# Gated attention with cached context, then top-two expert mixing and shared expert

A Trainium2 kernel in raw Bass, and a series of changes to it. Each change is traced through the code, then its result is given.

The kernel runs 2048 tokens in four chunks of 512 through a normalisation, query, key and value products, attention over cached and new keys, a gated residual and a second normalisation with router logits. In most products each float32 operand is split into a high and a low part, and three of the four partial products are summed in PSUM. After the chunks, tokens are routed to two of eight experts, scattered to expert slots in DRAM, passed tile by tile through a software-pipelined expert loop, and joined with a shared expert. Every engine has its own instruction stream; eight fixed PSUM banks and a few SBUF regions are shared between engines. Counting semaphores, mostly compared with multiples of the chunk number plus a step, order all reads and writes between engines.

## The inputs

The reference program's inputs, by name, type and shape:

~~~text
x: float32 [32, 64, 256]
ctx_2048: float32 [32, 64, 256]
mask_BxSx4224_bf0: bool [32, 64, 528]
g_xattn: float32 [1]
g_ffn: float32 [1]
L0_xattn_wq: float32 [256, 256]
L0_xattn_wk: float32 [256, 256]
L0_xattn_wv: float32 [256, 256]
L0_xattn_wo: float32 [256, 256]
L0_ffn_gate_w: float32 [8, 256]
L0_ffn_expert_fc1: float32 [8, 176, 256]
L0_ffn_expert_fc2: float32 [8, 176, 256]
L0_ffn_expert_proj: float32 [8, 256, 176]
L0_ffn_shared_fc1: float32 [704, 256]
L0_ffn_shared_fc2: float32 [704, 256]
L0_ffn_shared_proj: float32 [256, 704]
L0_ffn_shared_gate_w: float32 [1, 256]
~~~

## The kernel

This version passes the check below. Parts that the changes do not touch are left out, as marked.

~~~python
from contextlib import ExitStack
import concourse.bass as bass
from concourse import mybir
P = 128
N_TOK, D = 2048, 256
KD = D // P
SEQ = 64
CH = 512
N_CH = N_TOK // CH
TPC = CH // P
N_T = N_TOK // P
N_E, TOP = 8, 2
F_E = 176
FH = F_E // 2
F_S = 704
S_FULL = F_S // P
S_REST = F_S - S_FULL * P
S_BLK = S_FULL + 1
EPS = 1e-5
SLOT_TILES = (N_TOK * TOP + N_E * (P - 1)) // P
SLOTS = SLOT_TILES * P
WA_W = 4 * KD * D
SFC_BLKS = 2 * S_FULL + 1
SFC_W = KD * SFC_BLKS * P
SW_W = SFC_W + S_BLK * D
SW_PIECE = SW_W // N_CH
EFC_W = N_E * KD * 2 * F_E
EPJ_W = N_E * 2 * D
E_PER_CH = 5
E_PIECES = 2 * E_PER_CH
E_PIECE = 973
EW_W = E_PIECES * E_PIECE
assert EW_W >= EFC_W + EPJ_W and SW_PIECE * N_CH == SW_W
C_ID = 0
C_TILE = C_ID + P
C_HALF = C_TILE + SLOT_TILES * N_E
C_EPS = C_HALF + TPC
C_W = C_EPS + TPC
R_IOTA, R_THR, R_SCAN = 0, N_E * N_T, 2 * N_E * N_T
R_W = 3 * N_E * N_T
F32 = mybir.dt.float32
F32R = mybir.dt.float32r
BF16 = mybir.dt.bfloat16
U32 = mybir.dt.uint32
I32 = mybir.dt.int32
ALU = mybir.AluOpType
ACT = mybir.ActivationFunctionType
AX_X = mybir.AxisListType.X
ds = bass.ds
THREE = ((0, 0), (0, 1), (1, 0))
def ring(base, j, depth=2):
    return base + max(0, j - depth + 1)
def build(nc, x, ctx_t, ctx_v, wa, sw, ew, rw, gates, consts, rconsts, tri, out):
    with ExitStack() as stack:
        def sb(name, shape, dt):
            return stack.enter_context(nc.sbuf_tensor(name, shape, dt))
        def sem(name):
            return stack.enter_context(nc.semaphore(name))
        x2_d = nc.dram_tensor("x2_d", [N_CH, P, TPC, D], F32, kind="Internal").ap()
        z_d = nc.dram_tensor("z_d", [N_T, P, D], F32, kind="Internal").ap()
        xs_d = nc.dram_tensor("xs_d", [SLOTS, D], F32, kind="Internal").ap()
        ys_d = nc.dram_tensor("ys_d", [SLOTS, D], F32, kind="Internal").ap()
        out_t = out.rearrange("(t p) d -> t p d", p=P)
        zs_d = z_d.rearrange("(c j) p d -> c p j d", j=TPC)
        EW = [sb(f"ew_{s}", [P, EW_W], F32R) for s in ("hi", "lo")]
        SW = [sb(f"sw_{s}", [P, SW_W], F32R) for s in ("hi", "lo")]
        XT = [sb(f"xt_{s}", [P, N_CH, KD, CH], F32R) for s in ("hi", "lo")]
        SH = [sb(f"sh_{s}", [P, 2, CH], F32R) for s in ("hi", "lo")]
        WA = [e[:, 0:WA_W].rearrange("p (w k n) -> p w k n", w=4, k=KD) for e in EW]
        KC = [e[:, 2048:4096].rearrange("p (m j n) -> p m j n", m=KD, j=TPC) for e in EW]
        QT = [e[:, 4096:5120].rearrange("p (m n) -> p m n", m=KD) for e in EW]
        XNT = [e[:, 5120:6144].rearrange("p (k n) -> p k n", k=KD) for e in EW]
        OT = [e[:, 6144:6656].rearrange("p (r m n) -> p r m n", r=2, m=KD) for e in EW]
        EFC = [e[:, 0:EFC_W] for e in EW]
        EPJ = [e[0:FH, EFC_W:EFC_W + EPJ_W] for e in EW]
        SFC = [s[:, 0:SFC_W].rearrange("p (k b n) -> p k b n", k=KD, b=SFC_BLKS) for s in SW]
        SPJ = [s[:, SFC_W:SW_W].rearrange("p (b n) -> p b n", b=S_BLK) for s in SW]
        EXT = [t[:, 0, :, :].rearrange("p k (r n) -> p r k n", r=4) for t in XT]
        EHT = [t[:, 1, :, :].rearrange("p k (r n) -> p r k n", r=4) for t in XT]
        XN = sb("xn2_all", [P, N_T, D], F32)
        ST = sb("weight_stage", [P, 2, 1024], F32)
        STF = ST[:].rearrange("p r n -> p (r n)")[:, 0:SW_PIECE]
        WK = sb("work", [P, 7168], F32)
        C = sb("consts_sb", [P, C_W], F32)
        TRI = sb("tri_sb", [P, 2 * P], BF16)
        RW = sb("router_w", [P, KD, N_E + 1], F32)
        G = sb("gates_sb", [P, 2], F32)
        TG = sb("tanh_gates", [P, 2], F32)
        XA = WK[:, 0:1024].rearrange("p (j n) -> p j n", j=TPC)
        XB = WK[:, 1024:2048].rearrange("p (j n) -> p j n", j=TPC)
        CR = WK[:, 2048:3072].rearrange("p (k n) -> p k n", k=KD)
        V = WK[:, 3072:5120].rearrange("p (j b n) -> p j b n", j=TPC, b=2)
        X2N = WK[:, 5120:6144].rearrange("p (j n) -> p j n", j=TPC)
        XTF = WK[:, 6144:6656].rearrange("p (k n) -> p k n", k=KD)
        PR = WK[:, 6656:6912].rearrange("p (r n) -> p r n", r=2)
        PT = WK[:, 6912:7168].rearrange("p (r n) -> p r n", r=2)
        STH = WK[:, 0:1024].rearrange("p (r n) -> p r n", r=2)
        SU = WK[:, 1024:2048].rearrange("p (r n) -> p r n", r=2)
        SHF = WK[:, 2048:3072].rearrange("p (r n) -> p r n", r=2)
        SX2 = WK[:, 3072:4096].rearrange("p (j n) -> p j n", j=TPC)
        EX = WK[:, 4096:5120].rearrange("p (r n) -> p r n", r=4)
        ETH = WK[:, 5120:5472].rearrange("p (r n) -> p r n", r=2)
        EU = WK[:, 5472:5824].rearrange("p (r n) -> p r n", r=2)
        EH = WK[:, 5824:6176].rearrange("p (r n) -> p r n", r=2)
        EY = WK[:, 6176:6688].rearrange("p (r n) -> p r n", r=2)
        rt = WK[:, 5120:5888].rearrange("p (i n) -> p i n", i=6)
        M = WK[:, 5888:6144].rearrange("p (i n) -> p i n", i=TOP)
        ECMP = WK[0:1, 6144:6144 + SLOT_TILES * N_E]
        V8 = WK[:, 6464:6592].rearrange("p (t e) -> p t e", e=N_E)
        I8 = WK[:, 6592:6720].bitcast(U32).rearrange("p (t e) -> p t e", e=N_E)
        RC = WK[:, 6720:6720 + R_W]
# ... lines 112 to 121 left out
        LG = sb("logits", [P, N_T, N_E + 1], F32)
        rsm = sb("route_small", [P, 8, N_T], F32)
        fence = sb("fence", [1, 1], F32)
        MB = sb("pair_mask_bf", [P, N_E * N_T], BF16)
        POS = sb("slot_of_pair", [P, TOP, N_T], U32)
        WP = sb("weight_of_pair", [P, TOP, N_T], F32)
        GS = sb("shared_gate", [P, N_T], F32)
        EIDF = sb("expert_of_tile_f", [1, SLOT_TILES + 1], F32)
        EID = sb("expert_of_tile", [1, SLOT_TILES + 1], I32)
        B = [stack.enter_context(nc.psum_tensor(f"bank{i}", [P, 512], F32)) for i in range(8)]
# ... lines 132 to 160 left out
        LAST = N_CH - 1
        E_LOOP0, E_LOOP_N, E_UNROLL = 3, (SLOT_TILES - 4) // 4, 4
        E_LOOP1 = E_LOOP0 + E_LOOP_N * E_UNROLL
        E_STEPS = SLOT_TILES + 2
        def e_steps(eng, step):
            for s in range(0, E_LOOP0):
                step(s, s % 4)
            with eng.Fori(0, E_LOOP_N) as it:
                for k in range(E_UNROLL):
                    step(it * E_UNROLL + (E_LOOP0 + k), (E_LOOP0 + k) % 4)
            for s in range(E_LOOP1, E_STEPS):
                step(s, s % 4)
        def live(s, back):
            return not isinstance(s, int) or 0 <= s - back < SLOT_TILES
        def at_least(eng, semaphore, n):
            if not isinstance(n, int) or n > 0:
                eng.wait_ge(semaphore, n)
        @block.sync
        def _(sp):
            sp.dma_start(C[:], consts).then_inc(d_const, 16)
            sp.dma_start(XA, x[0]).then_inc(d_x, 16)
            for i in range(2):
                sp.dma_start(ST[:, i, :], wa[:, i * 1024:(i + 1) * 1024]).then_inc(d_wa[i], 16)
            sp.dma_start(CR, ctx_t[0]).then_inc(d_ct, 16)
            sp.dma_start(G[:], gates).then_inc(d_const, 16)
            sp.dma_start(RW[:], rw).then_inc(d_const, 16)
            sp.dma_start(TRI[:], tri).then_inc(d_const, 16)
            def load_cached_values(c):
                sp.dma_start(V[SEQ:P, :, 0, :], ctx_v[c, 0]).then_inc(d_cv, 16)
                sp.dma_start(V[0:SEQ, :, 1, :], ctx_v[c, 1]).then_inc(d_cv, 16)
            load_cached_values(0)
            sp.dma_start(XB, x[0]).then_inc(d_xb, 16)
            sp.wait_ge(zeroed, 1)
            sp.dma_start(xs_d.rearrange("(n p) d -> p n d", p=P),
                         SH[0][:, 0:1, 0:D].bitcast(F32).broadcast_to([P, SLOT_TILES, D])).then_inc(d_zero, 16)
            def chunk(c, more):
                if more is None:
                    sp.wait_ge(wa_hi, 2)
                    sp.wait_ge(wa_lo, 2)
                else:
                    sp.wait_ge(sw_hi, c)
                    sp.wait_ge(sw_lo, c)
                sp.dma_start(STF, sw[:, ds(c * SW_PIECE, SW_PIECE)]).then_inc(d_sw, 16)
                if more is not False:
                    sp.wait_ge(p_xt, 2 * c + 2)
                    sp.dma_start(XA, x[c + 1]).then_inc(d_x, 16)
                    sp.wait_ge(a_ct, c + 1)
                    sp.wait_ge(g_ct, c + 1)
                    sp.dma_start(CR, ctx_t[c + 1]).then_inc(d_ct, 16)
                    sp.wait_ge(p_av, 4 * c + 4)
                    load_cached_values(c + 1)
                sp.wait_ge(v_x2, 4 * c + 4)
                sp.dma_start(x2_d[c], XB).then_inc(d_x2, 16)
                sp.wait_ge(v_xn2, 4 * c + 4)
                sp.dma_start(XN[:, ds(c * TPC, TPC), :], X2N).then_inc(d_xn, 16)
                if more is not False:
                    sp.wait_ge(d_x2, 16 * c + 16)
                    sp.wait_ge(v_st2, 4 * c + 4)
                    sp.dma_start(XB, x[c + 1]).then_inc(d_xb, 16)
            chunk(0, None)
            with sp.Fori(1, LAST) as c:
                chunk(c, True)
            chunk(LAST, False)
            sp.wait_ge(p_av, 4 * N_CH)
            sp.dma_start(RC, rconsts).then_inc(d_rc, 16)
            sp.wait_ge(sw_hi, N_CH)
            sp.wait_ge(sw_lo, N_CH)
            def s_chunk(s, pieces):
                sp.wait_ge(d_x2, 16 * N_CH)
                sp.wait_ge(d_xn, 16 * N_CH)
                sp.wait_ge(p_av, 4 * N_CH)
                at_least(sp, d_z, 16 * s)
                sp.dma_start(SX2, x2_d[s]).then_inc(d_sx2, 16)
                for k in range(pieces):
                    n = s * E_PER_CH + k
                    if k >= 2:
                        sp.wait_ge(ew_hi, n - 1)
                        sp.wait_ge(ew_lo, n - 1)
                    else:
                        sp.wait_ge(ew_hi, s * E_PER_CH)
                        sp.wait_ge(ew_lo, s * E_PER_CH)
                    sp.dma_start(ST[:, k % 2, 0:E_PIECE], ew[:, ds(n * E_PIECE, E_PIECE)]).then_inc(d_ew[k % 2], 16)
                sp.wait_ge(v_z, 4 * s + 4)
                sp.dma_start(zs_d[s], SX2).then_inc(d_z, 16)
            with sp.Fori(0, 2) as s:
                s_chunk(s, E_PER_CH)
            sp.wait_ge(d_sc, 16 * TOP * N_T)
            for i in range(4):
                sp.dma_start(EX[:, i, :], xs_d[i * P:(i + 1) * P, :]).then_inc(d_ex[i], 16)
            def e_step(s, u):
                if live(s, -4) and (not isinstance(s, int) or s + 4 < SLOT_TILES):
                    sp.wait_ge(e_xx, s + 1)
                    sp.dma_start(EX[:, u, :], xs_d[ds((s + 4) * P, P), :]).then_inc(d_ex[u], 16)
                if live(s, 2):
                    sp.wait_ge(e_y, s - 1)
                    sp.dma_start(ys_d[ds((s - 2) * P, P), :], EY[:, u % 2, :]).then_inc(d_ey[u % 2], 16)
            for s in range(0, E_LOOP0):
                e_step(s, s % 4)
            with sp.Fori(0, E_LOOP_N) as it:
                for k in range(E_UNROLL):
                    s = it * E_UNROLL + (E_LOOP0 + k)
                    e_step(s, (E_LOOP0 + k) % 4)
            for s in range(E_LOOP1, E_STEPS):
                e_step(s, s % 4)
            def load_z(t0, n):
                for i in range(n):
                    sp.dma_start(Z[:, i, :], z_d[t0 + i]).then_inc(d_zl[i], 16)
            def store_out(t0, n):
                for i in range(n):
                    sp.wait_ge(v_c2, t0 + i + 1)
                    sp.dma_start(out_t[t0 + i], Z[:, i, :]).then_inc(d_out, 16)
            s_chunk(2, 0)
            sp.wait_ge(d_z, 16 * 3)
            load_z(0, 4)
            sp.wait_ge(d_sx2, 48)
            sp.dma_start(SX2, x2_d[3]).then_inc(d_sx2, 16)
            with sp.Fori(0, 2) as q:
                store_out(q * 4, 4)
                sp.wait_ge(d_out, 16 * 4 * q + 64)
                load_z(q * 4 + 4, 4)
            store_out(8, 4)
            sp.wait_ge(v_z, 16)
            sp.dma_start(zs_d[3], SX2).then_inc(d_z, 16)
# ... lines 284 to 289 left out
        def _(pe):
            def chain(dst, pairs):
                for n, (a, b) in enumerate(pairs):
                    last = nc.tensor.matmul(dst, a, b, start=(n == 0), stop=(n == len(pairs) - 1))
                return last
            def transposed(src, bank0, c, p, done):
                for j in (2 * p, 2 * p + 1):
                    for k in range(KD):
                        o = k * 2 * P + (j % 2) * P
                        last = nc.tensor.transpose(bank0[:, o:o + P], src[:, j, k * P:(k + 1) * P], ident)
                last.then_inc(done, 1)
            pe.wait_ge(d_const, 64)
            pe.wait_ge(wa_hi, 2)
            pe.wait_ge(wa_lo, 2)
            def values(c, j):
                pe.wait_ge(a_v, ring(4 * c, j))
                if j < 2:
                    pe.wait_ge(v_qk, 4 * c + 3 + j)
                last = chain(B[2 + j % 2][:, 0:D],
                             [(XNT[a][:, k, j * P:(j + 1) * P], WA[b][:, 2, k, :]) for k in range(KD) for a, b in THREE])
                last.then_inc(p_v, 1)
# ... lines 311 to 315 left out
            def probs_t(c, j):
                pe.wait_ge(a_exp, 4 * c + j + 1)
                pe.wait_ge(v_pt, ring(4 * c, j))
                nc.tensor.transpose(B[j % 2][:, 0:P], PR[:, j % 2, :], ident).then_inc(p_pt, 1)
            def attend(c, j):
                pe.wait_ge(v_pt, 4 * c + j + 1)
                pe.wait_ge(a_v, 4 * c + j + 1)
                if j == 0:
                    pe.wait_ge(d_cv, 32 * c + 32)
                pe.wait_ge(v_ot, 4 * c + j)
                if j == 0:
                    pe.wait_ge(v_lg, c)
                for m in range(KD):
                    for b in range(2):
                        o = m * P + b * SEQ
                        last = nc.tensor.matmul(B[6][:, o:o + SEQ], V[:, j, b, m * P:(m + 1) * P],
                                                PT[:, j % 2, b * SEQ:(b + 1) * SEQ], start=True, stop=True)
                last.then_inc(p_av, 1)
            def project(c, j):
                pe.wait_ge(a_ot, 4 * c + j + 1)
                pe.wait_ge(v_ot, 4 * c + j + 1)
                pe.wait_ge(v_x2, 4 * c + j)
                last = chain(B[7][:, 0:D],
                             [(OT[a][:, j % 2, k, :], WA[b][:, 3, k, :]) for k in range(KD) for a, b in THREE])
                last.then_inc(p_wo, 1)
            with pe.Fori(0, N_CH) as c:
                pe.wait_ge(a_x2t, 2 * c)
                pe.wait_ge(v_x2t, 2 * c)
                for p in range(2):
                    pe.wait_ge(v_xn, 4 * c + 2 * p + 2)
                    transposed(XA, B[p], c, p, p_xt)
                pe.wait_ge(a_xt, 2 * c + 2)
                pe.wait_ge(v_xt, 2 * c + 2)
                for i in range(4):
                    pe.wait_ge(a_v, 4 * c)
                    pe.wait_ge(v_qk, ring(4 * c, i))
                    w, m = i // 2, i % 2
                    last = chain(B[2 + i % 2][:],
                                 [(WA[a][:, w, k, m * P:(m + 1) * P], XNT[b][:, k, :]) for k in range(KD) for a, b in THREE])
                    last.then_inc(p_qk, 1)
                values(c, 0)
                pe.wait_ge(a_qk, 4 * c + 4)
                pe.wait_ge(v_qk, 4 * c + 4)
                pe.wait_ge(a_ct, c + 1)
                pe.wait_ge(g_ct, c + 1)
                scores(c, 0)
                values(c, 1)
# ... lines 363 to 377 left out
                project(c, 2)
                project(c, 3)
                pe.wait_ge(v_pt, 4 * c + 4)
                for p in range(2):
                    pe.wait_ge(v_xn2, 4 * c + 2 * p + 2)
                    transposed(X2N, B[p], c, p, p_x2t)
                pe.wait_ge(v_ot, 4 * c + 4)
                for p in range(2):
                    pe.wait_ge(a_x2f, 2 * c + p + 1)
                    for j in (2 * p, 2 * p + 1):
                        last = chain(B[6][:, j * 16:j * 16 + N_E + 1],
                                     [(XTF[:, k, (j % 2) * P:(j % 2 + 1) * P], RW[:, k, :]) for k in range(KD)])
                    last.then_inc(p_rt, 1)
            def route():
                pe.wait_ge(v_r, R_MASK)
                nc.tensor.matmul(B[5][:, 0:P], TRI[:, 0:P], MB[:], start=True, stop=True)
                nc.tensor.matmul(B[5][:, P:2 * P], TRI[:, P:2 * P], MB[:], start=True, stop=True).then_inc(p_r, 1)
            def fc(s, j):
                pe.wait_ge(v_h, ring(6 * s, j))
                if j < S_FULL:
                    for i in range(2):
# ... lines 399 to 406 left out
            def s_at(s):
                return ds(s, 1)
# ... lines 409 to 418 left out
            def s_chunk(s, early=False):
                if early:
                    pe.wait_ge(a_x2t, 2 * N_CH)
                    pe.wait_ge(v_x2t, 2 * N_CH)
                    pe.wait_ge(v_lg, N_CH)
                    pe.wait_ge(sw_hi, N_CH)
                    pe.wait_ge(sw_lo, N_CH)
                fc(s, 0)
                fc(s, 1)
                pe.wait_ge(v_z, 4 * s)
                for j in range(2, S_BLK):
                    pj(s, j - 2)
                    fc(s, j)
                pj(s, S_BLK - 2)
                pj(s, S_BLK - 1)
            pe.wait_ge(a_x2t, 2 * N_CH)
            pe.wait_ge(v_x2t, 2 * N_CH)
            pe.wait_ge(v_x2, 4 * N_CH)
            pe.wait_ge(sw_hi, N_CH)
            pe.wait_ge(sw_lo, N_CH)
            route()
            pe.wait_ge(v_pos, 1)
            with pe.Fori(0, 2) as s:
                s_chunk(s)
            pe.wait_ge(v_z, 8)
            pe.wait_ge(v_h, 12)
            pe.wait_ge(ew_hi, E_PIECES)
            pe.wait_ge(ew_lo, E_PIECES)
            def xx(s_first, s, u, visit):
                w = (u + 2) % 4
                pe.wait_ge(d_ex[w], visit)
                at_least(pe, e_xh, s_first - 1)
                at_least(pe, e_xl, s_first - 1)
                for k in range(KD):
                    last = nc.tensor.transpose(B[w % 2][:, k * P:(k + 1) * P], EX[:, w, k * P:(k + 1) * P], ident)
                last.then_inc(e_xx, 1)
            def expert(n):
                return pe.value_load(EID[0:1, ds(n, 1)], min_val=0, max_val=N_E - 1)
            def e_step(s, u, visit):
                if live(s, 0):
                    e = expert(s)
                    pe.wait_ge(e_xh, s + 1)
                    pe.wait_ge(e_xl, s + 1)
                    at_least(pe, e_h, s - 1)
                    last = chain(B[2 + u % 2][:, 0:2 * F_E],
                                 [(EXT[a][:, u % 2, k, :], EFC[b][:, ds(e * (KD * 2 * F_E) + k * 2 * F_E, 2 * F_E)])
                                  for k in range(KD) for a, b in THREE])
                    last.then_inc(e_fc, 1)
                if live(s, 1):
                    pe.wait_ge(e_h, s)
                    at_least(pe, e_hh, s - 2)
                    at_least(pe, e_hl, s - 2)
                    v = (u + 1) % 2
                    for m in range(2):
                        last = nc.tensor.transpose(B[4 + v][0:FH, m * P:(m + 1) * P],
                                                   EH[:, v, m * FH:(m + 1) * FH], ident)
                    last.then_inc(e_hx, 1)
                if live(s, 2):
                    e = expert(s - 2)
                    pe.wait_ge(e_hh, s - 1)
                    pe.wait_ge(e_hl, s - 1)
                    at_least(pe, e_y, s - 3)
                    last = chain(B[6 + u % 2][:, 0:D],
                                 [(EHT[a][0:FH, u % 2, m, :], EPJ[b][:, ds(e * (2 * D) + m * D, D)])
                                  for m in range(2) for a, b in THREE])
                    last.then_inc(e_pj, 1)
                if live(s, -2):
                    xx(s + 2, s, u, visit)
            pe.wait_ge(v_eid, 1)
            xx(0, -2, 2, 16)
            xx(1, -1, 3, 16)
            for s in range(0, E_LOOP0):
                e_step(s, s % 4, 16 * ((s + 2) // 4) + 16)
            with pe.Fori(0, E_LOOP_N) as it:
                for k in range(E_UNROLL):
                    e_step(it * E_UNROLL + (E_LOOP0 + k), (E_LOOP0 + k) % 4, it * 16 + 16 * ((E_LOOP0 + k + 2) // 4) + 16)
            for s in range(E_LOOP1, E_STEPS):
                e_step(s, s % 4, 16 * ((s + 2) // 4) + 16)
            pe.wait_ge(e_y, SLOT_TILES)
            for s in (2, 3):
                s_chunk(s)
        @block.scalar
        def _(act):
            def copy(dst, src, scale=1.0):
                return nc.scalar.activation(dst, src, ACT.Copy, scale=scale)
            for i in range(2):
                act.wait_ge(d_wa[i], 16)
                copy(EW[0][:, i * 1024:(i + 1) * 1024], ST[:, i, :]).then_inc(wa_hi, 1)
            act.wait_ge(d_const, 64)
            nc.scalar.activation(TG[:], G[:], ACT.Tanh).then_inc(tanh_g, 1)
            def v_evac(c, j):
                act.wait_ge(p_v, 4 * c + j + 1)
                act.wait_ge(p_av, 4 * c)
                copy(V[0:SEQ, j, 0, :], B[2 + j % 2][0:SEQ, 0:D])
                copy(V[SEQ:P, j, 1, :], B[2 + j % 2][SEQ:P, 0:D]).then_inc(a_v, 1)
            def exps(c, j):
                act.wait_ge(v_mx, 4 * c + j + 1)
                act.wait_ge(p_pt, ring(4 * c, j))
                if j == 0:
                    act.wait_ge(v_x2, 4 * c)
                for b in range(2):
                    r = slice(b * SEQ, (b + 1) * SEQ)
                    last = nc.scalar.activation(PR[r, j % 2, :], B[4 + j % 2][r, b * P:(b + 1) * P],
                                                ACT.Exp, bias=nmx[r, j % 2:j % 2 + 1], accum_out=den[r, j:j + 1])
                last.then_inc(a_exp, 1)
            def o_hi(c, j):
                act.wait_ge(p_av, 4 * c + j + 1)
                act.wait_ge(p_wo, ring(4 * c, j))
                copy(OT[0][:, j % 2, :, :], B[6][:, 0:D].rearrange("p (m n) -> p m n", m=KD))\
                    .then_inc(a_ot, 1)
            with act.Fori(0, N_CH) as c:
                act.wait_ge(d_ct, 16 * c + 16)
                act.wait_ge(p_sc, 4 * c)
                copy(KC[0][:, :, :, SEQ:SEQ + P], CR[:].rearrange("p k (j n) -> p k j n", j=TPC)).then_inc(a_ct, 1)
                act.wait_ge(p_v, 4 * c)
                act.wait_ge(p_qk, 4 * c)
                for p in range(2):
                    act.wait_ge(p_xt, 2 * c + p + 1)
                    copy(XNT[0][:, :, p * 2 * P:(p + 1) * 2 * P], B[p][:].rearrange("p (k n) -> p k n", k=KD)).then_inc(a_xt, 1)
                for i in range(4):
                    act.wait_ge(p_qk, 4 * c + i + 1)
                    if i < 2:
                        copy(QT[0][:, i, :], B[2 + i % 2][:], scale=D ** -0.5).then_inc(a_qk, 1)
                    else:
                        copy(new_keys(KC[0], i - 2), halves(B[2 + i % 2])).then_inc(a_qk, 1)
                v_evac(c, 0)
                act.wait_ge(d_sw, 16 * c + 16)
                copy(SW[0][:, ds(c * SW_PIECE, SW_PIECE)], STF).then_inc(sw_hi, 1)
                v_evac(c, 1)
                exps(c, 0)
# ... lines 549 to 557 left out
                for p in range(2):
                    act.wait_ge(p_x2t, 2 * c + p + 1)
                    act.wait_ge(p_rt, 2 * c + p)
                    src = B[p][:].rearrange("p (k n) -> p k n", k=KD)
                    copy(XTF[:], src).then_inc(a_x2f, 1)
                    copy(XT[0][:, ds(c, 1), :, p * 2 * P:(p + 1) * 2 * P].rearrange("p o k n -> p (o k) n"), src)\
                        .then_inc(a_x2t, 1)
# ... lines 565 to 567 left out
            def s_block(s, j, piece):
                rows = P if j < S_FULL else S_REST
                act.wait_ge(p_fc, 6 * s + j + 1)
                act.wait_ge(v_u, ring(6 * s, j))
                nc.scalar.activation(STH[0:rows, j % 2, :], B[2 * (j % 2)][0:rows, :], ACT.Tanh, scale=0.5).then_inc(a_th, 1)
                if piece:
                    n = s * E_PER_CH + j
                    act.wait_ge(d_ew[j % 2], s * (16 * ((E_PER_CH + 1 - j % 2) // 2)) + 16 * (j // 2) + 16)
                    copy(EW[0][:, ds(n * E_PIECE, E_PIECE)], ST[:, j % 2, 0:E_PIECE]).then_inc(ew_hi, 1)
                act.wait_ge(v_h, 6 * s + j + 1)
                act.wait_ge(p_pj, ring(6 * s, j))
                copy(SH[0][0:rows, j % 2, :], SHF[0:rows, j % 2, :]).then_inc(a_hh, 1)
            act.wait_ge(d_x2, 16 * N_CH)
            act.wait_ge(d_zero, 16)
            act.wait_ge(p_wo, 4 * N_CH)
            with act.Fori(0, 2) as s:
                for j in range(S_BLK):
                    s_block(s, j, j < E_PER_CH)
            def e_step(s, u):
                if live(s, -2):
                    w = (u + 2) % 2
                    act.wait_ge(e_xx, s + 3)
                    at_least(act, e_fc, s + 1)
                    copy(EXT[0][:, w, :, :], B[w][:, 0:D].rearrange("p (k n) -> p k n", k=KD)).then_inc(e_xh, 1)
                if live(s, 0):
                    act.wait_ge(e_fc, s + 1)
                    at_least(act, e_u, s - 1)
                    nc.scalar.activation(ETH[:, u % 2, :], B[2 + u % 2][:, 0:F_E], ACT.Tanh, scale=0.5).then_inc(e_th, 1)
                if live(s, 1):
                    v = (u + 1) % 2
                    act.wait_ge(e_hx, s)
                    at_least(act, e_pj, s - 2)
                    copy(EHT[0][0:FH, v, :, :], B[4 + v][0:FH, 0:D].rearrange("p (m n) -> p m n", m=2)).then_inc(e_hh, 1)
                if live(s, 2):
                    act.wait_ge(e_pj, s - 1)
                    if isinstance(s, int):
                        at_least(act, d_ey[u % 2], 16 * ((s - 2) // 2))
                    else:
                        act.wait_ge(d_ey[u % 2], (s - 2 - u % 2) * 8)
                    copy(EY[:, u % 2, :], B[6 + u % 2][:, 0:D]).then_inc(e_y, 1)
            act.wait_ge(p_fc, 12)
            act.wait_ge(p_rt, 2 * N_CH)
# ... lines 610 to 616 left out
        def _(dve):
            def sub(dst, src, hi):
                return nc.vector.tensor_tensor(dst, src, hi.bitcast(F32), ALU.subtract)
            def ln1_stats(c):
                dve.wait_ge(d_x, c * 16 + 16)
                for j in range(TPC):
                    last = nc.vector.bn_stats(st1[:, j, :], XA[:, j, :])
                last.then_inc(v_st1, 1)
                dve.wait_ge(v_st1, c + 1)
                nc.vector.memset(fence[0:1, 0:1], 0.0)
                for j in range(TPC):
                    last = nc.vector.bn_aggr(mv1[:, j, :], st1[:, j, :])
                last.then_inc(v_mv1, 1)
            def ln1_apply(c):
                dve.wait_ge(g_rs1, c + 1)
                for j in range(TPC):
                    nc.vector.tensor_scalar(XA[:, j, :], XA[:, j, :], mv1[:, j, 0:1], rs1[:, j:j + 1],
                                            ALU.subtract, ALU.mult).then_inc(v_xn, 1)
            def row_max(c, j):
                dve.wait_ge(p_sc, 4 * c + j + 1)
                for b in range(2):
                    r = slice(b * SEQ, (b + 1) * SEQ)
                    last = nc.vector.reduce_max(nmx[r, j % 2:j % 2 + 1],
                                                B[4 + j % 2][r, b * P:(b + 1) * P], AX_X, negate=True)
                last.then_inc(v_mx, 1)
            def probs_out(c, j):
                dve.wait_ge(p_pt, 4 * c + j + 1)
                dve.wait_ge(p_av, ring(4 * c, j))
                nc.vector.tensor_copy(PT[:, j % 2, :], B[j % 2][:, 0:P]).then_inc(v_pt, 1)
            def o_lo(c, j):
                dve.wait_ge(a_ot, 4 * c + j + 1)
                dve.wait_ge(p_wo, ring(4 * c, j))
                sub(OT[1][:, j % 2, :, :], B[6][:, 0:D].rearrange("p (m n) -> p m n", m=KD),
                    OT[0][:, j % 2, :, :]).then_inc(v_ot, 1)
            def residual(c, j):
                nc.vector.reciprocal(rden[:, j, 0:1], den[:, j:j + 1]).then_inc(v_rd, 1)
                dve.wait_ge(v_rd, 8 * c + 2 * j + 1)
                nc.vector.tensor_tensor(rden[:, j, 1:2], rden[:, j, 0:1], TG[:, 0:1], ALU.mult).then_inc(v_rd, 1)
                dve.wait_ge(v_rd, 8 * c + 2 * j + 2)
                if j == 0:
                    dve.wait_ge(d_xb, 16 * c + 16)
                dve.wait_ge(p_wo, 4 * c + j + 1)
                nc.vector.scalar_tensor_tensor(out=XB[:, j, :], in0=B[7][:, 0:D],
                                               scalar=rden[:, j, 1:2], in1=XB[:, j, :],
                                               op0=ALU.mult, op1=ALU.add).then_inc(v_x2, 1)
                dve.wait_ge(v_x2, 4 * c + j + 1)
                nc.vector.bn_stats(st2[:, j, :], XB[:, j, :]).then_inc(v_st2, 1)
                dve.wait_ge(v_st2, 4 * c + j + 1)
                nc.vector.memset(fence[0:1, 0:1], 0.0)
                nc.vector.bn_aggr(mv2[:, j, :], st2[:, j, :]).then_inc(v_mv2, 1)
            def ln2_apply(c, p):
                dve.wait_ge(g_rs2, 2 * c + p + 1)
                if p == 0:
                    dve.wait_ge(p_x2t, 2 * c)
                    dve.wait_ge(d_xn, 16 * c)
                for j in (2 * p, 2 * p + 1):
                    nc.vector.tensor_scalar(X2N[:, j, :], XB[:, j, :], mv2[:, j, 0:1], rs2[:, j:j + 1],
                                            ALU.subtract, ALU.mult).then_inc(v_xn2, 1)
            def chunk(c, more):
                dve.wait_ge(p_v, 4 * c)
                for p in range(2):
                    dve.wait_ge(a_xt, 2 * c + p + 1)
                    sub(XNT[1][:, :, p * 2 * P:(p + 1) * 2 * P], B[p][:].rearrange("p (k n) -> p k n", k=KD),
                        XNT[0][:, :, p * 2 * P:(p + 1) * 2 * P]).then_inc(v_xt, 1)
                dve.wait_ge(p_sc, 4 * c)
                for i in range(4):
                    dve.wait_ge(a_qk, 4 * c + i + 1)
                    if i < 2:
                        nc.vector.scalar_tensor_tensor(out=QT[1][:, i, :], in0=B[2 + i % 2][:], scalar=D ** -0.5,
                                                       in1=QT[0][:, i, :].bitcast(F32),
                                                       op0=ALU.mult, op1=ALU.subtract).then_inc(v_qk, 1)
                    else:
                        sub(new_keys(KC[1], i - 2), halves(B[2 + i % 2]), new_keys(KC[0], i - 2)).then_inc(v_qk, 1)
                if more:
                    ln1_stats(c + 1)
                row_max(c, 0)
                row_max(c, 1)
                probs_out(c, 0)
                if more:
                    ln1_apply(c + 1)
                row_max(c, 2)
                probs_out(c, 1)
                o_lo(c, 0)
                row_max(c, 3)
                probs_out(c, 2)
                o_lo(c, 1)
                residual(c, 0)
                probs_out(c, 3)
                o_lo(c, 2)
                residual(c, 1)
                o_lo(c, 3)
                residual(c, 2)
                ln2_apply(c, 0)
                residual(c, 3)
                for p in range(2):
                    if p == 1:
                        ln2_apply(c, 1)
                    dve.wait_ge(a_x2t, 2 * c + p + 1)
                    sub(XT[1][:, ds(c, 1), :, p * 2 * P:(p + 1) * 2 * P].rearrange("p o k n -> p (o k) n"),
                        B[p][:].rearrange("p (k n) -> p k n", k=KD),
                        XT[0][:, ds(c, 1), :, p * 2 * P:(p + 1) * 2 * P].rearrange("p o k n -> p (o k) n")).then_inc(v_x2t, 1)
                dve.wait_ge(p_rt, 2 * c + 2)
                nc.vector.tensor_copy(LG[:, ds(c * TPC, TPC), :],
                                      B[6][:, 0:TPC * 16].rearrange("p (j n) -> p j n", j=TPC)[:, :, 0:N_E + 1]).then_inc(v_lg, 1)
            nc.vector.memset(SH[0][:, 0:1, 0:D].bitcast(F32), 0.0).then_inc(zeroed, 1)
            ln1_stats(0)
            for i in range(2):
                dve.wait_ge(wa_hi, i + 1)
                sub(EW[1][:, i * 1024:(i + 1) * 1024], ST[:, i, :], EW[0][:, i * 1024:(i + 1) * 1024]).then_inc(wa_lo, 1)
            dve.wait_ge(d_const, 64)
            dve.wait_ge(tanh_g, 1)
            ln1_apply(0)
            with dve.Fori(0, LAST) as c:
                chunk(c, True)
            chunk(LAST, False)
            steps = [0]
            def step(ins):
                steps[0] += 1
                ins.then_inc(v_r, 1)
                dve.wait_ge(v_r, steps[0])
# ... lines 737 to 740 left out
            def over_e(col):
                return col.unsqueeze(2).broadcast_to([P, N_T, N_E])
            dve.wait_ge(v_lg, N_CH)
            dve.wait_ge(d_rc, 16)
            dve.wait_ge(d_xn, 16 * N_CH)
# ... lines 746 to 802 left out
            def s_block(s, j, piece):
                rows = P if j < S_FULL else S_REST
                h1, h2 = B[2 * (j % 2)], B[2 * (j % 2) + 1]
                h2 = h2[0:rows, :] if j < S_FULL else h1[S_REST:2 * S_REST, :]
                dve.wait_ge(a_th, 6 * s + j + 1)
                nc.vector.scalar_tensor_tensor(out=SU[0:rows, j % 2, :], in0=STH[0:rows, j % 2, :], scalar=1.0,
                                               in1=h1[0:rows, :], op0=ALU.add, op1=ALU.mult).then_inc(v_u, 1)
                dve.wait_ge(v_u, 6 * s + j + 1)
                dve.wait_ge(a_hh, ring(6 * s, j))
                nc.vector.tensor_tensor(SHF[0:rows, j % 2, :], SU[0:rows, j % 2, :], h2, ALU.mult).then_inc(v_h, 1)
                if piece:
                    n = s * E_PER_CH + j
                    dve.wait_ge(ew_hi, n + 1)
                    sub(EW[1][:, ds(n * E_PIECE, E_PIECE)], ST[:, j % 2, 0:E_PIECE], EW[0][:, ds(n * E_PIECE, E_PIECE)])\
                        .then_inc(ew_lo, 1)
                dve.wait_ge(a_hh, 6 * s + j + 1)
                dve.wait_ge(v_h, 6 * s + j + 1)
                sub(SH[1][0:rows, j % 2, :], SHF[0:rows, j % 2, :], SH[0][0:rows, j % 2, :]).then_inc(v_hl, 1)
            def s_sums(s):
                dve.wait_ge(p_pj, 6 * s + 6)
                dve.wait_ge(d_sx2, 16 * s + 16)
                for t in range(TPC):
                    nc.vector.scalar_tensor_tensor(out=SX2[:, t, :], in0=B[4 + t][:, 0:D], scalar=GS[:, ds(s * TPC + t, 1)],
                                                   in1=SX2[:, t, :], op0=ALU.mult, op1=ALU.add).then_inc(v_z, 1)
            with dve.Fori(0, 2) as s:
                for j in range(S_BLK):
                    s_block(s, j, j < E_PER_CH)
                s_sums(s)
            def e_step(s, u):
                if live(s, -2):
                    w = (u + 2) % 2
                    dve.wait_ge(e_xh, s + 3)
                    sub(EXT[1][:, w, :, :], B[w][:, 0:D].rearrange("p (k n) -> p k n", k=KD), EXT[0][:, w, :, :]).then_inc(e_xl, 1)
                if live(s, 0):
                    h = B[2 + u % 2]
                    dve.wait_ge(e_th, s + 1)
                    nc.vector.scalar_tensor_tensor(out=EU[:, u % 2, :], in0=ETH[:, u % 2, :], scalar=1.0, in1=h[:, 0:F_E],
                                                   op0=ALU.add, op1=ALU.mult).then_inc(e_u, 1)
                    dve.wait_ge(e_u, s + 1)
                    at_least(dve, e_hx, s - 1)
                    nc.vector.tensor_tensor(EH[:, u % 2, :], EU[:, u % 2, :], h[:, F_E:2 * F_E], ALU.mult).then_inc(e_h, 1)
                if live(s, 1):
                    v = (u + 1) % 2
                    dve.wait_ge(e_hh, s)
                    sub(EHT[1][0:FH, v, :, :], B[4 + v][0:FH, 0:D].rearrange("p (m n) -> p m n", m=2), EHT[0][0:FH, v, :, :])\
                        .then_inc(e_hl, 1)
# ... lines 849 to 862 left out
        def _(pool):
# ... lines 864 to 867 left out
            def rstd1(c):
                pool.wait_ge(v_mv1, c + 1)
                pool.wait_ge(v_xn, 4 * c)
                rstd(mv1, rs1, 0, TPC, g_var1, g_rs1, c + 1)
            def rstd2(c, p):
                pool.wait_ge(v_mv2, 4 * c + 2 * p + 2)
                pool.wait_ge(v_xn2, 4 * c)
                rstd(mv2, rs2, 2 * p, 2 * p + 2, g_var2, g_rs2, 2 * c + p + 1)
            def cached_lo(c):
                pool.wait_ge(a_ct, c + 1)
                pool.wait_ge(p_sc, 4 * c)
                for k in range(KD):
                    last = nc.gpsimd.tensor_tensor(KC[1][:, k, :, SEQ:SEQ + P], CR[:, k, :].rearrange("p (j n) -> p j n", j=TPC),
                                                   KC[0][:, k, :, SEQ:SEQ + P].bitcast(F32), ALU.subtract)
                last.then_inc(g_ct, 1)
            def chunk(c, more):
                cached_lo(c)
                if more:
                    rstd1(c + 1)
                pool.wait_ge(sw_hi, c + 1)
                nc.gpsimd.tensor_tensor(SW[1][:, ds(c * SW_PIECE, SW_PIECE)], STF,
                                        SW[0][:, ds(c * SW_PIECE, SW_PIECE)].bitcast(F32), ALU.subtract).then_inc(sw_lo, 1)
                rstd2(c, 0)
                rstd2(c, 1)
            pool.wait_ge(d_const, 64)
            rstd1(0)
            with pool.Fori(0, LAST) as c:
                chunk(c, True)
            chunk(LAST, False)
            pool.wait_ge(v_pos, 1)
            pool.wait_ge(d_zero, 16)
            pool.wait_ge(d_xn, 16 * N_CH)
            for i in range(TOP):
                for t in range(N_T):
                    nc.gpsimd.indirect_dma_start(out=xs_d, out_offset=bass.IndirectOffsetOnAxis(ap=POS[:, i, t:t + 1], axis=0),
                                                 in_=XN[:, t, :], in_offset=None).then_inc(d_sc, 16)
            pool.wait_ge(d_sc, 16 * TOP * N_T)
            n_even, n_odd = (SLOT_TILES + 1) // 2, SLOT_TILES // 2
            pool.wait_ge(d_ey[0], 16 * n_even)
            pool.wait_ge(d_ey[1], 16 * n_odd)
            for t in range(N_T):
                if t >= 4:
                    pool.wait_ge(v_c2, t - 3)
                for i, dst in enumerate((G1, G2)):
                    nc.gpsimd.indirect_dma_start(out=dst[:, t % 4, :], out_offset=None, in_=ys_d,
                                                 in_offset=bass.IndirectOffsetOnAxis(ap=POS[:, i, t:t + 1], axis=0))\
                        .then_inc(d_g[t % 4], 16)
R_SHIFT = 2
R_MASK = R_SHIFT + 3 + 2 + 2 * TOP + 1
def new_keys(kc, m):
    return kc[:, m, :, :].rearrange("p j (q n) -> p j q n", q=4)[:, :, 0:4:3, :]
def halves(bank):
    return bank[:].rearrange("p (j b n) -> p j b n", j=TPC, b=2)
def layout(inputs):
# ... lines 922 to 955 left out
    rconsts = np.stack([np.repeat(np.arange(N_E), N_T), np.tile(np.arange(N_T) * P, N_E),
                        np.tile(np.arange(N_T) > 0, N_E)]).astype(f).reshape(1, R_W)
# ... lines 958 to 962 left out
def kernel(**inputs):
# ... lines 964 to 967 left out
    args = {k: nc.dram_tensor(k + "_dram", v.shape, mybir.dt.from_np(v.dtype), kind="ExternalInput").ap()
            for k, v in arrays.items()}
    out = nc.dram_tensor("out_dram", (N_TOK, D), F32, kind="ExternalOutput").ap()
# ... lines 971 to 974 left out
~~~

## The check

Each version is built for the chip and then run in the instruction-level simulator with its race detector on. The run must end, and the outputs must be finite and agree with the reference within bounds. A version can fail by a data race (a PSUM bank conflict among them), a semaphore race, a deadlock, NaN or inf, wrong values, a read of memory that it has not written, or a refusal by the build. The simulator fills memory that was never written with NaN and refuses most reads of bytes that still belong to an earlier tile.

## Change 1, to the kernel above

~~~diff
--- before.py
+++ after.py
@@ -347,12 +347,13 @@
                 pe.wait_ge(a_xt, 2 * c + 2)
                 pe.wait_ge(v_xt, 2 * c + 2)
                 for i in range(4):
-                    pe.wait_ge(a_v, 4 * c)
+                    pe.wait_ge(a_qk, ring(4 * c, i))
                     pe.wait_ge(v_qk, ring(4 * c, i))
                     w, m = i // 2, i % 2
                     last = chain(B[2 + i % 2][:],
                                  [(WA[a][:, w, k, m * P:(m + 1) * P], XNT[b][:, k, :]) for k in range(KD) for a, b in THREE])
                     last.then_inc(p_qk, 1)
+                pe.wait_ge(v_lg, c)
                 values(c, 0)
                 pe.wait_ge(a_qk, 4 * c + 4)
                 pe.wait_ge(v_qk, 4 * c + 4)
@@ -381,7 +382,7 @@
                 for p in range(2):
                     pe.wait_ge(v_xn2, 4 * c + 2 * p + 2)
                     transposed(X2N, B[p], c, p, p_x2t)
-                pe.wait_ge(v_ot, 4 * c + 4)
+                pe.wait_ge(a_v, 4 * c + 4)
                 for p in range(2):
                     pe.wait_ge(a_x2f, 2 * c + p + 1)
                     for j in (2 * p, 2 * p + 1):
~~~

The query and key products wait on `a_qk` instead of `a_v`, a wait on `v_lg` is added before `values(c, 0)`, and the router waits on `a_v` instead of `v_ot`. Two things are to be checked: whether `v_evac` has finished with B[2] and B[3] before the next chunk's products overwrite them, and whether `o_hi` and `o_lo` have finished with B[6] before the router writes it.

`v_evac(c, j)` reads `B[2 + j % 2]` and raises `a_v` once, four times a chunk. Ahead of the router of chunk c - 1, PE now stands at `pe.wait_ge(a_v, 4 * c + 4)`, which for that chunk is 4c, and the next query product lies behind it. Inside a chunk `ring(4 * c, i)` is 4c, 4c, 4c + 1, 4c + 2 for both `a_qk` and `v_qk`. Product 2 thus enters B[2] after both engines have read product 0, and product 3 enters B[3] after product 1. Both banks are free at every overwrite.

The last reads of B[6] are `o_hi(c, 3)`, raising `a_ot` to 4c + 4, and `o_lo(c, 3)`, raising `v_ot` to 4c + 4. `project(c, 3)` waits for both values and precedes the router on PE. The dropped wait repeated one already passed.

The added `pe.wait_ge(v_lg, c)` needs the `LG` copy of chunk c - 1. That copy waits for `p_rt` at 2c, raised by router products that PE issued earlier, so no circle closes; at c = 0 the wait is for zero.

Verdict: it passes the check.

Result: the version passed the check.

## Change 2, to the kernel above

~~~diff
--- before.py
+++ after.py
@@ -524,7 +524,7 @@
             def o_hi(c, j):
                 act.wait_ge(p_av, 4 * c + j + 1)
                 act.wait_ge(p_wo, ring(4 * c, j))
-                copy(OT[0][:, j % 2, :, :], B[6][:, 0:D].rearrange("p (m n) -> p m n", m=KD))\
+                copy(OT[0][:, j % 2, :, :], B[6][:, (j % 2) * D:(j % 2 + 1) * D].rearrange("p (m n) -> p m n", m=KD))\
                     .then_inc(a_ot, 1)
             with act.Fori(0, N_CH) as c:
                 act.wait_ge(d_ct, 16 * c + 16)
@@ -637,7 +637,7 @@
                 for b in range(2):
                     r = slice(b * SEQ, (b + 1) * SEQ)
                     last = nc.vector.reduce_max(nmx[r, j % 2:j % 2 + 1],
-                                                B[4 + j % 2][r, b * P:(b + 1) * P], AX_X, negate=True)
+                                                B[5][r, (j % 2) * D + b * P:(j % 2) * D + (b + 1) * P], AX_X, negate=True)
                 last.then_inc(v_mx, 1)
             def probs_out(c, j):
                 dve.wait_ge(p_pt, 4 * c + j + 1)
~~~

`o_hi` now reads a half of B[6] chosen by `j % 2`, and `row_max` reads a half of B[5] chosen the same way. Two things are to be checked: whether `attend(c, j)` writes the half of B[6] that `o_hi(c, j)` reads and `o_lo(c, j)` subtracts from, and whether `scores(c, j)` writes the half of B[5] that `row_max(c, j)` reads.

`attend(c, j)` writes `B[6][:, o:o + SEQ]` with `o` at 0, 64, 128 and 192, so columns 0 to 255 for every `j`, and `o_lo` subtracts from `B[6][:, 0:D]`. For odd `j`, `o_hi` now reads columns 256 to 511, which `attend` does not fill. This is a fault, but it is reached second: `o_hi(0, 1)` needs `p_av` at 2, and attention needs the maxima first.

`exps` still reads `B[4 + j % 2]`, so `scores(0, 0)` goes to B[4] and `scores(0, 1)` to B[5]. `row_max(0, 0)` waits for `p_sc` at 1, which covers `scores(0, 0)` alone. It then reads B[5], partitions 0–63, columns 0–127. The PE writes of `scores(0, 1)` into that bank are counted only when `p_sc` reaches 2.

A VectorE read and TensorE writes thus meet in B[5] with no order between them. The PSUM page of the Trainium skill says that the hardware does not arbitrate such a pair in one bank and quadrant. The first `row_max` is a data race, and it would take its maximum from the wrong bank besides.

Verdict: it fails with a data race.

Result: the version failed with a data race.

~~~text
PsumBankConflict: PSUM bank conflict (core 0): DVE READ(bank5) and the earlier PE WRITE(bank5) both use PSUM bank 5, partitions 0-31, and nothing orders them: the earlier instruction is PE instruction #56 and engine DVE is only synchronized with PE instructions through #44. Two engines may not access one 2048-byte PSUM bank within the same 32-partition quadrant at the same time, reads included and whether or not their bytes overlap (here partitions 0-127 on PE and 0-63 on DVE): the bank is one single-ported RAM per partition and the hardware does not arbitrate. On trn2 the NEFF runs to completion and NRT reports TRAINIUM_NC_ERROR_TYPE_PSUM_COLLISION (NRT_EXEC_COMPLETED_WITH_ERR, code 1004), a colliding read can return corrupted data and a colliding Activation or DVE write is mostly dropped; measured for every pairing of a PE write, an Activation read or write and a DVE read or write in one block, clean across quadrants and across banks. Order the two with a semaphore wait, or put them on different banks. (neuron-cc's scheduler fences such pairs, in a pass concourse does not run; Tile serializes the accesses to each PSUM bank.)
[cut]
~~~

## Change 3, to the kernel above

~~~diff
--- before.py
+++ after.py
@@ -46,7 +46,8 @@
 ALU = mybir.AluOpType
 ACT = mybir.ActivationFunctionType
 AX_X = mybir.AxisListType.X
-ds = bass.ds
+def ds(start, size):
+    return slice(start, start + size) if isinstance(start, int) else bass.ds(start, size)
 THREE = ((0, 0), (0, 1), (1, 0))
 def ring(base, j, depth=2):
     return base + max(0, j - depth + 1)
@@ -165,7 +166,7 @@
         def e_steps(eng, step):
             for s in range(0, E_LOOP0):
                 step(s, s % 4)
-            with eng.Fori(0, E_LOOP_N) as it:
+            for it in range(0, E_LOOP_N):
                 for k in range(E_UNROLL):
                     step(it * E_UNROLL + (E_LOOP0 + k), (E_LOOP0 + k) % 4)
             for s in range(E_LOOP1, E_STEPS):
@@ -218,7 +219,7 @@
                     sp.wait_ge(v_st2, 4 * c + 4)
                     sp.dma_start(XB, x[c + 1]).then_inc(d_xb, 16)
             chunk(0, None)
-            with sp.Fori(1, LAST) as c:
+            for c in range(1, LAST):
                 chunk(c, True)
             chunk(LAST, False)
             sp.wait_ge(p_av, 4 * N_CH)
@@ -242,7 +243,7 @@
                     sp.dma_start(ST[:, k % 2, 0:E_PIECE], ew[:, ds(n * E_PIECE, E_PIECE)]).then_inc(d_ew[k % 2], 16)
                 sp.wait_ge(v_z, 4 * s + 4)
                 sp.dma_start(zs_d[s], SX2).then_inc(d_z, 16)
-            with sp.Fori(0, 2) as s:
+            for s in range(0, 2):
                 s_chunk(s, E_PER_CH)
             sp.wait_ge(d_sc, 16 * TOP * N_T)
             for i in range(4):
@@ -256,7 +257,7 @@
                     sp.dma_start(ys_d[ds((s - 2) * P, P), :], EY[:, u % 2, :]).then_inc(d_ey[u % 2], 16)
             for s in range(0, E_LOOP0):
                 e_step(s, s % 4)
-            with sp.Fori(0, E_LOOP_N) as it:
+            for it in range(0, E_LOOP_N):
                 for k in range(E_UNROLL):
                     s = it * E_UNROLL + (E_LOOP0 + k)
                     e_step(s, (E_LOOP0 + k) % 4)
@@ -274,7 +275,7 @@
             load_z(0, 4)
             sp.wait_ge(d_sx2, 48)
             sp.dma_start(SX2, x2_d[3]).then_inc(d_sx2, 16)
-            with sp.Fori(0, 2) as q:
+            for q in range(0, 2):
                 store_out(q * 4, 4)
                 sp.wait_ge(d_out, 16 * 4 * q + 64)
                 load_z(q * 4 + 4, 4)
@@ -338,7 +339,7 @@
                 last = chain(B[7][:, 0:D],
                              [(OT[a][:, j % 2, k, :], WA[b][:, 3, k, :]) for k in range(KD) for a, b in THREE])
                 last.then_inc(p_wo, 1)
-            with pe.Fori(0, N_CH) as c:
+            for c in range(0, N_CH):
                 pe.wait_ge(a_x2t, 2 * c)
                 pe.wait_ge(v_x2t, 2 * c)
                 for p in range(2):
@@ -438,7 +439,7 @@
             pe.wait_ge(sw_lo, N_CH)
             route()
             pe.wait_ge(v_pos, 1)
-            with pe.Fori(0, 2) as s:
+            for s in range(0, 2):
                 s_chunk(s)
             pe.wait_ge(v_z, 8)
             pe.wait_ge(v_h, 12)
@@ -489,7 +490,7 @@
             xx(1, -1, 3, 16)
             for s in range(0, E_LOOP0):
                 e_step(s, s % 4, 16 * ((s + 2) // 4) + 16)
-            with pe.Fori(0, E_LOOP_N) as it:
+            for it in range(0, E_LOOP_N):
                 for k in range(E_UNROLL):
                     e_step(it * E_UNROLL + (E_LOOP0 + k), (E_LOOP0 + k) % 4, it * 16 + 16 * ((E_LOOP0 + k + 2) // 4) + 16)
             for s in range(E_LOOP1, E_STEPS):
@@ -526,7 +527,7 @@
                 act.wait_ge(p_wo, ring(4 * c, j))
                 copy(OT[0][:, j % 2, :, :], B[6][:, 0:D].rearrange("p (m n) -> p m n", m=KD))\
                     .then_inc(a_ot, 1)
-            with act.Fori(0, N_CH) as c:
+            for c in range(0, N_CH):
                 act.wait_ge(d_ct, 16 * c + 16)
                 act.wait_ge(p_sc, 4 * c)
                 copy(KC[0][:, :, :, SEQ:SEQ + P], CR[:].rearrange("p k (j n) -> p k j n", j=TPC)).then_inc(a_ct, 1)
@@ -580,7 +581,7 @@
             act.wait_ge(d_x2, 16 * N_CH)
             act.wait_ge(d_zero, 16)
             act.wait_ge(p_wo, 4 * N_CH)
-            with act.Fori(0, 2) as s:
+            for s in range(0, 2):
                 for j in range(S_BLK):
                     s_block(s, j, j < E_PER_CH)
             def e_step(s, u):
@@ -726,7 +727,7 @@
             dve.wait_ge(d_const, 64)
             dve.wait_ge(tanh_g, 1)
             ln1_apply(0)
-            with dve.Fori(0, LAST) as c:
+            for c in range(0, LAST):
                 chunk(c, True)
             chunk(LAST, False)
             steps = [0]
@@ -824,7 +825,7 @@
                 for t in range(TPC):
                     nc.vector.scalar_tensor_tensor(out=SX2[:, t, :], in0=B[4 + t][:, 0:D], scalar=GS[:, ds(s * TPC + t, 1)],
                                                    in1=SX2[:, t, :], op0=ALU.mult, op1=ALU.add).then_inc(v_z, 1)
-            with dve.Fori(0, 2) as s:
+            for s in range(0, 2):
                 for j in range(S_BLK):
                     s_block(s, j, j < E_PER_CH)
                 s_sums(s)
@@ -891,7 +892,7 @@
                 rstd2(c, 1)
             pool.wait_ge(d_const, 64)
             rstd1(0)
-            with pool.Fori(0, LAST) as c:
+            for c in range(0, LAST):
                 chunk(c, True)
             chunk(LAST, False)
             pool.wait_ge(v_pos, 1)
~~~

The `Fori` loops shown become Python loops unrolled at build time, and `ds` returns a plain slice for an integer start. Two things are to be checked: whether `live`, `at_least` and the `d_ey` branch, given integers, yield the same steps and wait counts as the register form, and whether the build accepts the repeated `value_load` calls of `expert` and the slices that `ds` returns.

`SLOT_TILES` is 39 and `E_LOOP_N` is 8, so the unrolled steps are s = 3 to 34. A register makes `live` true. With integers the extremes are s + 4 = 38 and s - 2 = 1, both within 0 to 38, so every branch is taken again. `at_least` omits only counts that are not positive. The smallest here is `s - 3` = 0, and a wait for zero holds nothing. For `d_ey`, `(s - 2 - u % 2) * 8` is 8(s - 2) for even s and 8(s - 3) for odd s, which equals `16 * ((s - 2) // 2)`.

`expert` was already called with integers in steps 0–2 and 35–40. There are now 78 loads, two for each of 39 tiles, and each `e` is used only by the chain after its load, so none must outlive the next. `e` is no Python integer, so its offsets still go through `bass.ds`.

For integers, `slice(start, start + size)` names the same elements and keeps the axis: `ds(c, 1)` is `c:c + 1`, as the `p o k n` rearrangement needs. All positive waits and all increments keep their counts.

Verdict: it passes the check.

Result: the version passed the check.
